# A change to a kernel

A Trainium2 kernel in Tile. Each change is traced through the code before it is run; then its result is given, and at the end why.

## The inputs

From the reference program:

~~~python
kernel_name = 'mk_adj_preln_d2_adj_512_3f3451'
def setup_inputs(seed: int = 0):
    np.random.seed(seed)
    _w = jnp.asarray
    def _rec_inputs():
        import jax
        import jax.numpy as jnp
        _gk = jax.random.key(seed)
        x = -0.0002928 + 1 * jax.random.normal(jax.random.fold_in(_gk, 1), (32, 512, 512), jnp.float32)
        _a = jax.random.bernoulli(jax.random.fold_in(_gk, 2), 0.0078125, (512, 512))
        _af = _a.astype(jnp.float32)
        adj = _af
        return x, adj
    x, adj = _rec_inputs()
    def _L0_gnn_setup():
        import jax, jax.numpy as jnp
        import numpy as np
        B, N, D, H = (4, 2048, 512, 8)
        HD = D // H
        key = jax.random.key(seed)
        ks = jax.random.split(key, 10)
        x = jax.random.normal(ks[0], (B, N, D), dtype=jnp.float32)
        adj = (jax.random.uniform(ks[1], (N, N)) < 0.1).astype(jnp.float32)
        s = 1.0 / np.sqrt(D)
        Wq = jax.random.normal(ks[2], (D, D), dtype=jnp.float32) * s
        Wk = jax.random.normal(ks[3], (D, D), dtype=jnp.float32) * s
        Wv = jax.random.normal(ks[4], (D, D), dtype=jnp.float32) * s
        Wo = jax.random.normal(ks[5], (D, D), dtype=jnp.float32) * s
        bq = jnp.zeros((D,), jnp.float32)
        bk = jnp.zeros((D,), jnp.float32)
        bv = jnp.zeros((D,), jnp.float32)
        bo = jnp.zeros((D,), jnp.float32)
        return {'x': x, 'adj': adj, 'Wq': Wq, 'bq': bq, 'Wk': Wk, 'bk': bk, 'Wv': Wv, 'bv': bv, 'Wo': Wo, 'bo': bo}
    _L0_gnn_all = _L0_gnn_setup()
    _L0_gnn_in = {k: v for k, v in _L0_gnn_all.items() if k in ('Wq', 'bq', 'Wk', 'bk', 'Wv', 'bv', 'Wo', 'bo', )}
    del _L0_gnn_all
    def _L1_gnn_setup():
        import jax, jax.numpy as jnp
        import numpy as np
        ALPHA = 0.2
        key = jax.random.key(seed)
        k0, k1, k2, k3 = jax.random.split(key, 4)
        B, N, C, F = (64, 1024, 512, 512)
        x = jax.random.normal(k0, (B, N, C), dtype=jnp.float32)
        W = jax.random.normal(k1, (C, F), dtype=jnp.float32) * (1.414 / np.sqrt(C + F))
        a = jax.random.normal(k2, (2 * F, 1), dtype=jnp.float32) * (1.414 / np.sqrt(2 * F + 1))
        beta = jnp.ones((1,), dtype=jnp.float32)
        mask = (jax.random.uniform(k3, (N, N)) < 0.3).astype(jnp.float32)
        return {'x': x, 'W': W, 'a': a, 'beta': beta, 'mask': mask}
    _L1_gnn_all = _L1_gnn_setup()
    _L1_gnn_in = {k: v for k, v in _L1_gnn_all.items() if k in ('W', 'a', 'beta', )}
    del _L1_gnn_all
    return {
        "x": x,
        "adj": adj,
        "L0_gnn_Wq": _L0_gnn_in["Wq"],
        "L0_gnn_bq": _L0_gnn_in["bq"],
        "L0_gnn_Wk": _L0_gnn_in["Wk"],
        "L0_gnn_bk": _L0_gnn_in["bk"],
        "L0_gnn_Wv": _L0_gnn_in["Wv"],
        "L0_gnn_bv": _L0_gnn_in["bv"],
        "L0_gnn_Wo": _L0_gnn_in["Wo"],
        "L0_gnn_bo": _L0_gnn_in["bo"],
        "L1_gnn_W": _L1_gnn_in["W"],
        "L1_gnn_a": _L1_gnn_in["a"],
        "L1_gnn_beta": _L1_gnn_in["beta"],
    }
~~~

## The kernel

This version passes the check below.

~~~python
from contextlib import ExitStack
import concourse.bass as bass
import concourse.tile as tile
from concourse import mybir
from concourse.bass import ts
from concourse.masks import make_identity
from concourse._compat import with_exitstack
F32 = mybir.dt.float32
BF16 = mybir.dt.bfloat16
I32 = mybir.dt.int32
AF = mybir.ActivationFunctionType
ALU = mybir.AluOpType
AX = mybir.AxisListType
BY_HAND = {
    mybir.EngineType.PE, mybir.EngineType.DVE, mybir.EngineType.Pool, mybir.EngineType.Activation,
}
P = 128
HD = 64
NEG = -1e9
EPS = 1e-5
ALPHA = 0.2
BIG = 3.0e38
VS = 2.0 ** 60
RMAX = 2.0 ** 60
H = 256
A11, A12, NA22, S1, S2, S3, S4 = range(7)
GAP = (12.0, 14.0, 28.0, 24.0)
GAPS = {0: (14.0, 1.0, 4.0, 24.0), 1: (12.0, 12.0, 2.0, 24.0)}
def product(nc, out, lhsT, rhs, start=True, stop=True, onto=False):
    for s in range(0, out.shape[0], HD):
        nc.tensor.matmul(
            out[s : s + HD], lhsT[:, s : s + HD], rhs, start=start, stop=stop, skip_group_check=onto
        )
def bcast_rows(ap, n):
    return bass.AP(tensor=ap.tensor, offset=ap.offset, ap=[[0, P], [1, n]])
@with_exitstack
def kernel_body(
    ctx: ExitStack,
    tc: tile.TileContext,
    x: bass.AP,
    adj: bass.AP,
    Wq: bass.AP,
    bq: bass.AP,
    Wk: bass.AP,
    bk: bass.AP,
    Wv: bass.AP,
    bv: bass.AP,
    Wo: bass.AP,
    bo: bass.AP,
    W: bass.AP,
    a: bass.AP,
    beta: bass.AP,
    out: bass.AP,
):
    nc = tc.nc
    B, N, D = x.shape
    T = N // P
    C = D // P
    NP = D // P
    const = ctx.enter_context(tc.tile_pool(name="const", bufs=1))
    def ctile(shape, name, dt=F32):
        return const.tile(shape, dt, name=name, tag=name)
    wq, wk, wv, wo = (ctile([P, 7, 2, H], n) for n in ("wq", "wk", "wv", "wo"))
    w1 = ctile([P, C, D], "w1")
    mhalf = ctile([P, T], "mhalf")
    nc.gpsimd.memset(mhalf, -0.5)
    ident = ctile([P, P], "ident")
    make_identity(nc, ident)
    ones = ctile([P, P], "ones")
    nc.gpsimd.memset(ones, 1.0)
    bq_c, bk_c, bv_c = ctile([P, C], "bq_c"), ctile([P, C], "bk_c"), ctile([P, C], "bv_c")
    for dst, src in ((bq_c, bq), (bk_c, bk), (bv_c, bv)):
        nc.gpsimd.dma_start(
            dst, bass.AP(tensor=src.tensor, offset=src.offset, ap=[[1, P], [P, C]]),
            allow_slow_non_contiguous=True,
        )
    beta_b = ctile([P, 1], "beta_b")
    nc.gpsimd.dma_start(beta_b, bcast_rows(beta, 1))
    adjT = ctile([P, T, N], "adjT", BF16)
    nmT = ctile([P, T, N], "nmT", BF16)
    edge8 = ctile([P, N], "edge8")
    wa1_r, wa2_r = ctile([P, D], "wa1_r"), ctile([P, D], "wa2_r")
    c_row = ctile([P, D], "c_row")
    fin = ctile([P, T, 2], "fin")
    dmax = ctile([P, 2, T], "dmax")
    rsum = ctile([P, B, NP], "rsum")
    bad = ctile([P, T], "bad")
    flag = ctile([1, 1], "flag", I32)
    dram = ctx.enter_context(tc.tile_pool(name="dram", bufs=2, space=bass.MemoryType.DRAM))
    def as_row(dst, col, name, mix=False):
        d = dram.tile([N], F32, name=f"row_{name}", tag="row")
        if mix:
            nc.sync.dma_start(d.rearrange("(p t) -> p t", t=T), col)
        else:
            nc.sync.dma_start(d.rearrange("(t p) -> p t", p=P), col, allow_slow_non_contiguous=True)
        nc.sync.dma_start(dst, d.unsqueeze(0).to_broadcast([P, N]))
    def mixed(ap):
        return ap.rearrange("p (q t) -> p t q", t=T)
    nc.vector.memset(fin, 0.0)
    nc.vector.memset(dmax, 0.0)
    fast = ExitStack()
    work = fast.enter_context(tc.tile_pool(name="work", bufs=2))
    psum = fast.enter_context(tc.tile_pool(name="psum", bufs=1, space=bass.MemoryType.PSUM))
    def wtile(shape, name, tag, bufs, dt=F32):
        return work.tile(shape, dt, name=name, tag=tag, bufs=bufs)
    clock = {"pe": 0.0, "dve": 0.0}
    spare, ends = [], []
    def run_spare(i):
        _, ready, cost, fn, _ = spare.pop(i)
        clock["dve"] = max(clock["dve"], ready) + cost
        fn()
    def pe(us):
        clock["pe"] += us
        till = clock["pe"] + 0.4
        while True:
            due = [i for i, (_, t, _) in enumerate(ends) if t <= till]
            fits = [
                (by, i) for i, (_, t, cost, _, by) in enumerate(spare)
                if max(clock["dve"], t) + cost <= till
            ]
            if due:
                ends.pop(due[0])[2]()
            elif fits:
                run_spare(min(fits)[1])
            else:
                return
    def dve(us):
        clock["dve"] = max(clock["dve"], clock["pe"]) + us
    def later(key, wait, by, cost, fn):
        now = max(clock["dve"], clock["pe"])
        spare.append((key, now + wait, cost, fn, now + by))
    def then(key, fn, wait=0.0):
        ends.append((key, clock["dve"] + wait, fn))
    def need(key):
        if any(e[0] == key for e in spare + ends):
            need_(key)
            clock["pe"] = max(clock["pe"], clock["dve"])
    def need_(key):
        while True:
            mine = [i for i, e in enumerate(ends) if e[0] == key]
            todo = [i for i, e in enumerate(spare) if e[0] == key]
            if mine:
                ends.pop(mine[0])[2]()
            elif todo:
                run_spare(todo[0])
            else:
                return
    adj_sb = []
    def load_adj():
        for t in range(T):
            r = wtile([P, N], f"adj_{t}", "at", 4)
            nc.sync.dma_start(r, adj.rearrange("(p t) k -> t p k", t=T)[t])
            adj_sb.append(r)
    def edges():
        e0 = wtile([P, T], "e0", "e0", 1)
        for t in range(T):
            nc.vector.tensor_reduce(e0[:, t : t + 1], adj_sb[t], axis=AX.X, op=ALU.max)
        nc.vector.tensor_scalar(e0, e0, 0.0, HD ** -0.5, op0=ALU.not_equal, op1=ALU.mult)
        as_row(edge8, e0, "e0", mix=True)
    def masks():
        for k, tag in enumerate(("x", "po", "pd", "s")):
            p = psum.tile([P, N], F32, name=f"pa_{k}", tag=tag)
            for t in range(T):
                nc.tensor.transpose(p[:, ts(t, P)], adj_sb[t][:, ts(k, P)], ident)
            nc.scalar.copy(
                adjT[:, k, :].rearrange("p (l t h) -> p t h l", t=T, h=T),
                p.rearrange("p (t h l) -> p t h l", t=T, h=T),
            )
        def mask(k):
            m = wtile([P, N], f"m_{k}", "y", 3)
            nc.vector.tensor_scalar(m, edge8, -(HD ** 0.5), 1.0, op0=ALU.mult, op1=ALU.add)
            m_ = m.rearrange("p (t q) -> p t q", t=T)
            nc.vector.tensor_tensor(m_, mixed(adjT[:, k, :]), m_, op=ALU.max)
            nc.vector.tensor_scalar(nmT[:, k, :], m, -NEG, NEG, op0=ALU.mult, op1=ALU.add)
        def other(t):
            sq = wtile([P, N], f"sq_{t}", "y", 3)
            nc.vector.scalar_tensor_tensor(sq, adj_sb[t], -1.0, adj_sb[t], op0=ALU.add, op1=ALU.mult)
            nc.vector.tensor_reduce(
                bad[:, t : t + 1], sq, axis=AX.X, op=ALU.max, apply_absolute_value=True
            )
        for k in range(T):
            later("nm", 1.0, 5.0, 1.9, lambda k=k: mask(k))
        for t in range(T):
            later("bad", 1.0, 200.0, 1.4, lambda t=t: other(t))
    def load_blocks(w, ap, name, queue):
        a21 = wtile([P, 2, H], f"a21_{name}", "hn", 4)
        for dst, r, c in ((w[:, A11], 0, 0), (w[:, NA22], 1, 1), (a21, 0, 1), (w[:, A12], 1, 0)):
            queue.dma_start(dst, ap[ts(r, H), ts(c, H)].rearrange("(c p) f -> p c f", p=P))
        return a21
    def combine(eng, w, a21, scale=None):
        if scale is not None:
            for t in (w[:, A11], w[:, A12], w[:, NA22], a21):
                eng.tensor_scalar(t, t, scale, 1.0, op0=ALU.mult, op1=ALU.mult)
        eng.tensor_tensor(w[:, S1], a21, w[:, NA22], op=ALU.add)
        eng.tensor_tensor(w[:, S2], w[:, S1], w[:, A11], op=ALU.subtract)
        eng.tensor_tensor(w[:, S3], w[:, A11], a21, op=ALU.subtract)
        eng.tensor_tensor(w[:, S4], w[:, A12], w[:, S2], op=ALU.subtract)
        eng.tensor_scalar(w[:, NA22], w[:, NA22], -1.0, 1.0, op0=ALU.mult, op1=ALU.mult)
    def value_row(a21, bvr):
        nc.gpsimd.dma_start(c_row, bcast_rows(bo, D))
        p = psum.tile([P, D], F32, name="pc", tag="x")
        for c in range(C):
            for o, blocks in enumerate(((wo[:, A11], wo[:, A12]), (a21, wo[:, NA22]))):
                product(
                    nc, p[:, ts(o, H)], bvr[:, c, :], blocks[c // 2][:, c % 2, :],
                    start=c == 0 and o == 0, stop=c == C - 1 and o == 1,
                )
        nc.vector.tensor_add(c_row, c_row, p)
        combine(nc.gpsimd, wo, a21)
    def row_constants():
        wa = wtile([P, 2, C], "wa", "wa", 1)
        def dot(g, c, ar):
            scr = wtile([P, D], f"scr_{g}_{c}", "y", 3)
            nc.vector.tensor_tensor_reduce(
                scr, w1[:, c, :], ar, 1.0, 0.0,
                op0=ALU.mult, op1=ALU.add, accum_out=wa[:, g, c : c + 1],
            )
            if c == C - 1:
                as_row((wa1_r, wa2_r)[g], wa[:, g, :], f"wa{g}")
        for g in range(2):
            ar = wtile([P, D], f"a_{g}", "s1", 1)
            nc.sync.dma_start(ar, bass.AP(tensor=a.tensor, offset=a.offset + g * D, ap=[[0, P], [1, D]]))
            for c in range(C):
                later("wa", 4.0, 60.0, 0.75, lambda g=g, c=c, ar=ar: dot(g, c, ar))
    def stats(src, name, mv):
        st = wtile([P, 6], f"st_{name}", "st", 4)
        nc.vector.bn_stats(st, src)
        nc.vector.bn_aggr(mv, st)
    def root(rstd, mv):
        nc.vector.tensor_scalar_add(rstd, mv[:, :, 1], EPS)
        nc.gpsimd.tensor_tensor(rstd, rstd, mhalf[:, : rstd.shape[1]], op=ALU.pow)
    def load(b):
        xs = []
        for t in range(T):
            r = wtile([P, D], f"x_{b}_{t}", "x", 4)
            (nc.scalar if b == 0 and t % 2 else nc.sync).dma_start(r, x[b, ts(t, P), :])
            xs.append(r)
        return xs
    def norm0(b, xs, wait=30.0, more=10.0):
        mv = wtile([P, T, 2], f"mv0_{b}", "mv0", 2)
        rstd = wtile([P, T], f"rs0_{b}", "rs0", 2)
        def first(t):
            stats(xs[t], f"a{b}_{t}", mv[:, t, :])
            n = T if b else 2
            if (t + 1) % n == 0:
                root(rstd[:, t + 1 - n : t + 1], mv[:, t + 1 - n : t + 1, :])
                for u in range(t + 1 - n, t + 1):
                    later(("x", b), more, more + 5.0, 0.55, lambda u=u: second(u))
        def second(t):
            nc.vector.tensor_scalar(
                xs[t], xs[t], mv[:, t, 0:1], rstd[:, t : t + 1], op0=ALU.subtract, op1=ALU.mult
            )
        for t in range(T):
            later(("x", b), wait, wait + 20.0, 0.95, lambda t=t: first(t))
    def pair(b, name, p, tag, bufs):
        return wtile([P, 2, N], f"{name}_{b}_{p}", tag, bufs)
    def block(pairs, k):
        i, j = divmod(k, 2)
        return pairs[i][:, :, ts(j, H)]
    def combos(b, name, pairs):
        b11, b12, b21, b22 = (block(pairs, k) for k in range(4))
        t2, t3 = (wtile([P, 2, H], f"{name}{i}_{b}", "T", 5) for i in (2, 3))
        nc.gpsimd.tensor_tensor(t3, b22, b12, op=ALU.subtract)
        nc.gpsimd.tensor_tensor(b12, b12, b11, op=ALU.subtract)
        nc.gpsimd.tensor_tensor(t2, b22, b12, op=ALU.subtract)
        return {"b11": b11, "b21": b21, "b22": b22, "t1": b12, "t2": t2, "t3": t3}
    def first_combo(b, name, pair0, eng):
        t1 = wtile([P, 2, H], f"{name}1_{b}", "T", 5)
        eng.tensor_tensor(t1, pair0[:, :, H:], pair0[:, :, :H], op=ALU.subtract)
        return t1
    def other_combos(b, name, pairs, t1):
        b11, b12, b21, b22 = (block(pairs, k) for k in range(4))
        t2, t3 = (wtile([P, 2, H], f"{name}{i}_{b}", "T", 5) for i in (2, 3))
        nc.gpsimd.tensor_tensor(t2, b22, t1, op=ALU.subtract)
        nc.gpsimd.tensor_tensor(t3, b22, b12, op=ALU.subtract)
        return {"b11": b11, "b21": b21, "b22": b22, "t1": t1, "t2": t2, "t3": t3}
    def fourth(b, name, B):
        B["t4"] = wtile([P, 2, H], f"{name}4_{b}", "T", 5)
        nc.gpsimd.tensor_tensor(B["t4"], B["t2"], B["b21"], op=ALU.subtract)
    def turn(b, st):
        xs = st["x"]
        need(("x", b))
        h = [pair(b, "hT", i, "hP", 2) for i in range(2)]
        def turned(p, c):
            for t in range(T):
                nc.tensor.transpose(p[:, ts(t, P)], xs[t][:, ts(c, P)], ident)
        for c, tag in ((2, "po"), (3, "qz")):
            p = psum.tile([P, 1 if c == 2 else 2, N], F32, name=f"pn{c}_{b}", tag=tag)[:, 0, :]
            turned(p, c)
            nc.scalar.activation(h[1][:, c - 2, :], p, AF.Relu)
        p = psum.tile([P, 2, N], F32, name=f"pn0_{b}", tag="s")
        for c in range(2):
            turned(p[:, c, :], c)
        nc.scalar.activation(h[0], p, AF.Relu)
        pe(2.4)
        st["h"] = h
    def seven(name, w, B, tokens, one, two, scale=1.0, more=None):
        def times(p, a, bl, start, onto=False):
            for m in range(2):
                for c in range(2):
                    wb, hb = w[:, a, c, :], B[bl][:, c, :]
                    lhsT, rhs = (hb, wb) if tokens else (wb, hb)
                    product(
                        nc, p[:, ts(m, H)], lhsT[:, ts(m, P)], rhs,
                        start=start and m == 0 and c == 0, stop=m == 1 and c == 1, onto=onto,
                    )
            pe(1.73)
        def tile1(tag):
            return psum.tile([P, N], F32, name=f"{tag}_{name}", tag=tag)
        x_ = tile1("x")
        times(x_, A11, "b11", True)
        y_ = tile1("y")
        nc.scalar.copy(y_, x_)
        yield
        qz = psum.tile([P, 2, N], F32, name=f"qz_{name}", tag="qz")
        z_ = qz[:, 1, :]
        times(qz[:, 0, :], S1, "t1", True)
        q_ = wtile([P, N], f"q5_{name}", "q5", 1)
        nc.scalar.activation(q_, qz[:, 0, :], AF.Copy, scale=scale)
        if more:
            more(q_)
        yield
        times(y_, S2, "t2", False, onto=True)
        nc.scalar.copy(z_, y_)
        yield
        times(x_, A12, "b21", False, onto=True)
        one(0, 0, x_)
        yield
        times(z_, S3, "t3", False, onto=True)
        two(1, 1, z_, q_)
        yield
        times(y_, S4, "b22", False, onto=True)
        two(0, 1, y_, q_)
        yield
        times(z_, NA22, "t4", False, onto=True)
        one(1, 0, z_)
    def halves(p):
        return p[:, 0:H], p[:, H:]
    def proj_q(b, st):
        q = st["qT"] = [wtile([P, N], f"qT_{b}_{f}", "qT", 4) for f in range(C)]
        def one(i, k, p):
            for m, ph in enumerate(halves(p)):
                f = 2 * i + m
                nc.vector.scalar_tensor_tensor(
                    q[f][:, ts(k, H)], ph, bq_c[:, f : f + 1], edge8[:, ts(k, H)],
                    op0=ALU.add, op1=ALU.mult,
                )
                dve(0.4)
        def two(i, k, p, r):
            for m, (ph, rh) in enumerate(zip(halves(p), halves(r))):
                f = 2 * i + m
                qh = q[f][:, ts(k, H)]
                nc.vector.scalar_tensor_tensor(
                    qh, ph, bq_c[:, f : f + 1], rh, op0=ALU.add, op1=ALU.add
                )
                dve(0.4)
                nc.gpsimd.tensor_tensor(qh, qh, edge8[:, ts(k, H)], op=ALU.mult)
        return seven(f"q{b}", wq, st["hT"], False, one, two)
    def proj_k(b, st):
        kT = st["kT"] = [wtile([P, N], f"kT_{b}_{f}", "kT", 4) for f in range(C)]
        def one(i, k, p):
            for m, ph in enumerate(halves(p)):
                f = 2 * i + m
                nc.scalar.activation(
                    kT[f][:, ts(k, H)], ph, AF.Identity, bias=bk_c[:, f : f + 1]
                )
        def two(i, k, p, r):
            for m, (ph, rh) in enumerate(zip(halves(p), halves(r))):
                f = 2 * i + m
                nc.vector.scalar_tensor_tensor(
                    kT[f][:, ts(k, H)], ph, bk_c[:, f : f + 1], rh, op0=ALU.add, op1=ALU.add
                )
                dve(0.4)
        return seven(f"k{b}", wk, st["hT"], False, one, two)
    def quarter(p):
        return p.rearrange("p (t f) -> p t f", t=2)
    def proj_v(b, st):
        v = st["v"] = [pair(b, "v", i, "vP", 2) for i in range(2)]
        def one(i, k, p):
            nc.scalar.copy(v[k][:, :, ts(i, H)], quarter(p))
        def two(i, k, p, r):
            nc.vector.tensor_tensor(v[k][:, :, ts(i, H)], quarter(p), quarter(r), op=ALU.add)
            dve(0.75)
        return seven(f"v{b}", wv, st["hT"], True, one, two)
    held, finished = [], set()
    def release():
        while held:
            held.pop(0)()
    def gap(b, j):
        return GAPS.get(b, GAP)[j]
    def scores(b, j, k, st, tag):
        if tag == "xy":
            ps = [psum.tile([P, N], F32, name=f"ps{s}_{b}_{j}_{k}", tag=tag[s]) for s in range(2)]
        else:
            p = psum.tile([P, 2, N], F32, name=f"ps_{b}_{j}_{k}", tag=tag)
            ps = [p[:, s, :] for s in range(2)]
        for s in range(2):
            rows = slice(s * HD, (s + 1) * HD)
            nc.tensor.matmul(
                ps[s], st["kT"][j][rows, ts(k, P)], st["qT"][j][rows, :], start=True, stop=True
            )
        pe(0.87)
        e = wtile([P, 2, N], f"e_{b}_{j}_{k}", "e", 4)
        if tag == "xy":
            for s in range(2):
                nc.vector.tensor_tensor(e[:, s, :], ps[s], nmT[:, k, :], op=ALU.add)
            dve(1.38)
        else:
            nc.vector.tensor_tensor(
                e, p, nmT[:, k, :].unsqueeze(1).to_broadcast([P, 2, N]), op=ALU.add
            )
            dve(1.2)
        st["e"][j].append(e)
        early = b == 0 and j < 2
        def total(k, e):
            if k == 1:
                st["es"][j] = wtile([P, 2, N], f"es_{b}_{j}", "es", 1)
            one, es = (st["e"][j][0] if k == 1 else st["es"][j]), st["es"][j]
            (nc.gpsimd if early else nc.vector).tensor_tensor(es, one, e, op=ALU.add)
        def rest():
            nc.scalar.activation(e, e, AF.Exp)
            if k and early:
                total(k, e)
            elif k:
                held.append(lambda: later(
                    "es", 2.2 if k < T - 1 else 1.2, gap(b, j) - 6.0 + k, 1.2, lambda: total(k, e)
                ))
                if ((b, j - 1) if j else (b - 1, NP - 1)) in finished or (b, j) == (0, 0):
                    release()
        if k < T - 1:
            rest()
        else:
            then("e", rest)
    def values(b, j, st):
        need("e")
        need("es")
        po = st["po"] = psum.tile([P, N], F32, name=f"po_{b}_{j}", tag="po")
        e, v = st["e"][j], st["v"]
        for k in range(T):
            for s in range(2):
                nc.tensor.matmul(
                    po[s * HD : (s + 1) * HD, :],
                    v[k // 2][:, k % 2, (2 * j + s) * HD : (2 * j + s + 1) * HD],
                    e[k][:, s, :], start=k == 0, stop=k == T - 1,
                )
        pe(3.5)
        if j % 2 == 0:
            st["o"].append(pair(b, "oT", j // 2, "oP", 3))
        nc.scalar.copy(st["o"][j // 2][:, j % 2, :], po)
    def finish(b, j, st):
        need("rd")
        pd = psum.tile([P, N], F32, name=f"pd_{b}_{j}", tag="pd")
        for s in range(2):
            nc.tensor.matmul(
                pd[s * HD : (s + 1) * HD, :], ones[:, :HD], st["es"][j][:, s, :], start=True, stop=True
            )
        pe(0.95)
        o = st["o"][j // 2][:, j % 2, :]
        rd = wtile([P, N], f"rd_{b}_{j}", "rd", 1)
        def divide(k):
            nc.vector.reciprocal(rd[:, ts(k, H)], pd[:, ts(k, H)])
            if k:
                then("rd", rest)
        def rest():
            junk = wtile([P, N], f"rj_{b}_{j}", "rj", 1, BF16)
            nc.scalar.activation(junk, rd, AF.Copy, accum_out=rsum[:, b, j : j + 1])
            nc.gpsimd.tensor_tensor(o, o, rd, op=ALU.mult)
        finished.add((b, j))
        release()
        for k in range(2):
            later("rd", 0.0, gap(b, (j + 1) % NP) + 3.0, 1.7, lambda k=k: divide(k))
    def residual(b, st, i, tag="x1", bufs=3):
        r = pair(b, "x1", i, tag, bufs)
        nc.sync.dma_start(r, x[b, ts(i, H), :].rearrange("(t p) f -> p t f", p=P))
        for t in range(2):
            nc.gpsimd.tensor_tensor(r[:, t, :], r[:, t, :], c_row, op=ALU.add)
        st["x1"].append(r)
    def out_proj(b, st):
        x1 = st["x1"]
        st["mv"] = wtile([P, T, 2], f"mv1_{b}", "mv1", 2)
        st["s12"] = wtile([P, 2, T], f"s12_{b}", "s12", 2)
        st["hn"] = [None] * T
        def add(i, k, p):
            r = x1[k][:, :, ts(i, H)]
            nc.vector.scalar_tensor_tensor(r, quarter(p), 1.0 / VS, r, op0=ALU.mult, op1=ALU.add)
            dve(0.75)
        def one(i, k, p):
            add(i, k, p)
            if i == 1:
                norm1(b, st, (0, 1))
        def two(i, k, p, r):
            add(i, k, p)
            if i == 0:
                norm1(b, st, (2, 3))
        def more(q_):
            for i in (1, 0):
                r = x1[1][:, :, ts(i, H)]
                nc.gpsimd.tensor_tensor(r, r, quarter(q_), op=ALU.add)
        return seven(f"w{b}", wo, st["oT"], True, one, two, 1.0 / VS, more)
    def norm1(b, st, rows):
        key = ("hn", b)
        mv = st["mv"][:, rows[0] : rows[-1] + 1, :]
        rstd = wtile([P, 2], f"rs1_{b}_{rows[0]}", "rs1", 2)
        def first(i):
            t = rows[i]
            stats(st["x1"][t // 2][:, t % 2, :], f"b{b}_{t}", mv[:, i, :])
            if i:
                root(rstd, mv)
                later(key, 2.5, 6.0, 0.4, second)
        def second():
            nb = wtile([P, 2], f"nb_{b}_{rows[0]}", "nb", 2)
            nc.vector.scalar_tensor_tensor(nb, mv[:, :, 0], -1.0, rstd, op0=ALU.mult, op1=ALU.mult)
            def rest(i):
                t = rows[i]
                hn = wtile([P, D], f"hn_{b}_{t}", "hn" if b < B - 1 else "x", 4)
                nc.scalar.activation(
                    hn, st["x1"][t // 2][:, t % 2, :], AF.Relu,
                    bias=nb[:, i : i + 1], scale=rstd[:, i : i + 1],
                )
                st["hn"][t] = hn
                for g, r in ((0, wa1_r), (1, wa2_r)):
                    later(key, 1.2, 10.0, 0.8, lambda t=t, g=g, r=r: third(t, g, r))
            for i in range(2):
                then(key, lambda i=i: rest(i), 1.8 * i)
        def third(t, g, r):
            scr = wtile([P, D], f"scr_{b}_{t}_{g}", "y", 3)
            nc.vector.tensor_tensor_reduce(
                scr, st["hn"][t], r, 1.0, 0.0, op0=ALU.mult, op1=ALU.add,
                accum_out=st["s12"][:, g, t : t + 1],
            )
            st["dots"] += 1
            if st["dots"] == 2 * T:
                logits(b, st)
        for i in range(2):
            later(key, 0.0, 6.0, 0.95, lambda i=i: first(i))
    def logits(b, st):
        s12 = st["s12"]
        row = wtile([P, N], f"s1_{b}", "s1", 1)
        as_row(row, s12[:, 0, :], f"s1_{b}", mix=True)
        def start(k):
            z = wtile([P, N], f"at_{b}_{k}", "at" if b < B - 1 else "qT", 4)
            nc.vector.scalar_tensor_tensor(
                z, row, s12[:, 1, k : k + 1], adjT[:, k, :], op0=ALU.add, op1=ALU.mult
            )
            nc.vector.scalar_tensor_tensor(z, z, ALPHA, z, op0=ALU.mult, op1=ALU.max)
            st["at"].append(z)
            def rest():
                nc.scalar.activation(z, z, AF.Exp)
                if k:
                    later(("at", b), 1.0, 8.0, 0.75, total)
            def total():
                if k == 1:
                    st["as"] = wtile([P, N], f"as_{b}", "as", 1)
                nc.vector.tensor_tensor(st["as"], st["at"][0] if k == 1 else st["as"], z, op=ALU.add)
            then(("at", b), rest)
        for k in range(T):
            later(("at", b), 4.5, 20.0, 1.5, lambda k=k: start(k))
    def diagonal(b, st):
        need(("hn", b))
        need(("at", b))
        pd = psum.tile([P, T, HD], F32, name=f"pe_{b}", tag="x")
        for t in range(T):
            product(nc, pd[:, t, :], mixed(st["as"])[:, t, :], ones[:, :HD], start=True, stop=True)
        pe(0.25)
        bd = wtile([P, T], f"bd_{b}", "bd", 2)
        nc.vector.tensor_scalar(bd, pd[:, :, 0], beta_b, 1.0, op0=ALU.mult, op1=ALU.mult)
        rd = wtile([P, T], f"rd1_{b}", "rd1", 2)
        nc.vector.reciprocal(rd, pd[:, :, 0])
        st["rd1"] = rd
        for k in range(T):
            d = mixed(st["at"][k])[:, k, :]
            nc.vector.scalar_tensor_tensor(d, ident, bd[:, k : k + 1], d, op0=ALU.mult, op1=ALU.add)
        dve(2.0)
        nc.vector.scalar_tensor_tensor(fin, st["mv"], 0.0, fin, op0=ALU.mult, op1=ALU.add)
        nc.vector.tensor_tensor(dmax[:, 0, :], dmax[:, 0, :], pd[:, :, 0], op=ALU.max)
        nc.vector.tensor_tensor(dmax[:, 1, :], dmax[:, 1, :], rd, op=ALU.max)
    def gather(b, c, st):
        p = psum.tile([P, N], F32, name=f"pg_{b}_{c}", tag="xy"[c % 2])
        for k in range(T):
            product(
                nc, p, st["hn"][k][:, ts(c, P)], st["at"][k], start=k == 0, stop=k == T - 1
            )
        pe(3.43)
        if c % 2 == 0:
            st["g"].append(pair(b, "gT", c // 2, "hP", 2))
        g = st["g"][c // 2][:, c % 2, :]
        nc.scalar.copy(g.rearrange("p (t q) -> p t q", t=T), mixed(p))
        st["gT"].append(g)
    def final(b, t, st):
        p = psum.tile([P, D], F32, name=f"py_{b}_{t}", tag="xy"[t % 2])
        for c in range(C):
            product(
                nc, p, st["gT"][c][:, ts(t, P)], w1[:, c, :], start=c == 0, stop=c == C - 1
            )
        pe(3.43)
        r = st["rd1"][:, t : t + 1]
        y = wtile([P, D], f"y_{b}_{t}", "y", 3)
        nc.scalar.activation(y, p, AF.Exp, scale=r)
        nc.vector.tensor_scalar(y, y, 1.0, -1.0, op0=ALU.min, op1=ALU.add)
        nc.vector.scalar_tensor_tensor(y, p, r, y, op0=ALU.mult, op1=ALU.max)
        dve(1.9)
        nc.gpsimd.tensor_tensor(y, y, st["x1"][t // 2][:, t % 2, :], op=ALU.add)
        nc.sync.dma_start(out[b, ts(t, P), :], y)
    states = {}
    def new_state(b):
        states[b] = {
            "x": load(b), "e": [[] for _ in range(NP)], "es": {}, "o": [], "x1": [], "at": [], "g": [], "gT": [],
            "dots": 0,
        }
        norm0(b, states[b]["x"], *((70.0, 4.0) if b > 2 else (20.0, 4.0) if b > 1 else (6.0, 2.0)))
    def unit(b, j):
        s = states.get(b)
        done = (b, j - 1) if j else (b - 1, NP - 1)
        if done[0] in states:
            values(*done, states[done[0]])
        if s is not None and j < NP:
            for k, tag in enumerate(("s", "xy", "qz", "s")):
                scores(b, j, k, s, tag)
    def denominators(b, j):
        done = (b, j - 1) if j else (b - 1, NP - 1)
        if done[0] in states:
            finish(*done, states[done[0]])
    def step(b):
        cur, nxt = states.get(b), states.get(b + 1)
        prev, old = states.get(b - 1), states.get(b - 2)
        def run(pieces):
            for _ in pieces:
                pass
        def V():
            run(proj_v(b, cur))
        def G(cs=range(C)):
            for c in cs:
                gather(b - 2, c, old)
        def Y(ts_=range(T)):
            for t in ts_:
                final(b - 2, t, old)
        def turned():
            turn(b + 1, nxt)
            if b + 2 < B:
                new_state(b + 2)
        def W():
            need("wa")
            need("bad")
            fourth(b - 1, "uT", prev["oT"])
            run(out_proj(b - 1, prev))
            if b == B:
                need_(("hn", b - 1))
        def H_():
            nxt["hT"] = combos(b + 1, "tT", nxt["h"])
        def K():
            fourth(b + 1, "tT", nxt["hT"])
            run(proj_k(b + 1, nxt))
        def U():
            need("rd")
            if b == B:
                prev["oT"] = other_combos(b - 1, "uT", prev["o"], prev["t1"])
            else:
                prev["oT"] = combos(b - 1, "uT", prev["o"])
        def T1():
            cur["t1"] = first_combo(b, "uT", cur["o"][0], nc.gpsimd)
        parts = {
            "V": V, "D": lambda: diagonal(b - 2, old), "G": G, "Y": Y, "N": turned, "W": W,
            "g": lambda: G((0, 1)), "h": lambda: G((2, 3)), "y": lambda: Y((0, 1)), "z": lambda: Y((2, 3)),
            "K": K, "U": U, "H": H_, "r": lambda: residual(b - 1, prev, 0),
            "t": T1, "s": lambda: residual(b, cur, 0), "J": judge,
            "R": lambda: residual(b - 1, prev, 1, *(("e", 4) if b == B else ())),
            "Q": lambda: run(proj_q(b + 1, nxt)),
            "c": lambda: value_row(ao, bvr), "w": row_constants,
        }
        order = {
            0: "0.VNH1.2c.3wK.Q", 1: "0.VUrR1.W2.NH3K.Q", B - 1: "0.VDU1.rGyRW2.z3.st", B: "0DgR.UWhY",
            B + 1: "DGJY",
        }.get(b, "0.VDU1.G2.rYNRWH3.KQ")
        unit_ = 0
        for part in order:
            if part.isdigit():
                unit_ = int(part)
                unit(b, unit_)
            elif part == ".":
                denominators(b, unit_)
            else:
                parts[part]()
        states.pop(b - 2, None)
    def judge():
        ok = wtile([P, T, 6], "ok", "ok", 1)
        nc.vector.tensor_scalar(ok[:, :, 0:2], fin, 0.0, 1.0, op0=ALU.is_equal, op1=ALU.mult)
        nc.vector.tensor_scalar(
            ok[:, :, 2:4], dmax.rearrange("p g t -> p t g"), RMAX, 1.0, op0=ALU.is_le, op1=ALU.mult
        )
        nc.vector.tensor_scalar(ok[:, :, 4], bad, 0.0, 1.0, op0=ALU.is_equal, op1=ALU.mult)
        rm = wtile([P, NP], "rm", "rm", 1)
        nc.vector.tensor_reduce(rm, rsum.rearrange("p b j -> p j b"), axis=AX.X, op=ALU.max)
        nc.vector.tensor_scalar(ok[:, :, 5], rm, RMAX, 1.0, op0=ALU.is_le, op1=ALU.mult)
        okm = wtile([P, 1], "okm", "okm", 1)
        nc.vector.tensor_reduce(okm, ok, axis=AX.XY, op=ALU.min)
        p = psum.tile([1, 1], F32, name="pok", tag="s")
        nc.tensor.matmul(p, okm, ones[:, 0:1], start=True, stop=True)
        nc.vector.tensor_scalar(flag, p, P - 0.5, 1.0, op0=ALU.is_lt, op1=ALU.mult)
    with tc.manual_schedule(engines=BY_HAND):
        nc.scalar.activation(bad, mhalf, AF.Exp)
        new_state(0)
        ak = load_blocks(wk, Wk, "k", nc.scalar)
        load_adj()
        aq = load_blocks(wq, Wq, "q", nc.sync)
        bvr = wtile([P, C, P], "bvr", "as", 1)
        y_ = psum.tile([P, N], F32, name="y_first", tag="y")
        qz = psum.tile([P, 2, N], F32, name="qz_first", tag="qz")
        for _ in range(4):
            for p in (y_, qz[:, 0, :], qz[:, 1, :]):
                for t in range(T):
                    product(nc, p[:, ts(t, P)], ones, ident, start=t == 0, stop=t == T - 1)
        need(("x", 0))
        combine(nc.vector, wk, ak)
        turn(0, states[0])
        t1 = first_combo(0, "tT", states[0]["h"][0], nc.vector)
        states[0]["hT"] = other_combos(0, "tT", states[0]["h"], t1)
        fourth(0, "tT", states[0]["hT"])
        edges()
        nc.vector.tensor_copy(bvr, bv_c.unsqueeze(2).to_broadcast([P, C, P]))
        combine(nc.gpsimd, wq, aq)
        for _ in proj_k(0, states[0]):
            pass
        av = load_blocks(wv, Wv, "v", nc.sync)
        new_state(1)
        ao = load_blocks(wo, Wo, "o", nc.sync)
        nc.sync.dma_start(w1, W.rearrange("(c p) f -> p c f", p=P))
        masks()
        combine(nc.gpsimd, wv, av, VS)
        for _ in proj_q(0, states[0]):
            pass
        need("nm")
        for b in range(B + 2):
            step(b)
    fast.close()
    again = nc.values_load(flag[0:1, 0:1], min_val=0, max_val=1,
                           skip_runtime_bounds_check_because="a comparison")
    with tc.If(again > 0):
        general_path(
            tc, x, adj, out, beta_b, ident, mhalf,
            ((wq, Wq), (wk, Wk), (wv, Wv), (wo, Wo)), w1, (bq_c, bk_c), (bv, bo, a),
        )
def general_path(tc, x, adj, out, beta_b, ident, mhalf, weights, w1, cols, rows):
    nc = tc.nc
    B, N, D = x.shape
    T = N // P
    C = D // P
    plain = []
    for w, ap in weights:
        w = w.rearrange("p a c f -> p (a c f)")[:, : C * D].rearrange("p (c f) -> p c f", c=C)
        nc.sync.dma_start(w, ap.rearrange("(c p) f -> p c f", p=P))
        plain.append(w)
    wq, wk, wv, wo = plain
    bq_c, bk_c = cols
    with ExitStack() as ctx:
        work = ctx.enter_context(tc.tile_pool(name="gwork", bufs=1))
        psum = ctx.enter_context(tc.tile_pool(name="gpsum", bufs=1, space=bass.MemoryType.PSUM))
        def wt(shape, name):
            return work.tile(shape, F32, name="g_" + name, tag="g_" + name)
        def pt(shape, name):
            return psum.tile(shape, F32, name="g_" + name, tag="g_p" + name[:2])
        bv_b, bo_b = wt([P, D], "bv"), wt([P, D], "bo")
        nc.sync.dma_start(bv_b, bcast_rows(rows[0], D))
        nc.sync.dma_start(bo_b, bcast_rows(rows[1], D))
        adj_sb, nmask = wt([P, T, N], "adj"), wt([P, T, N], "nmask")
        nc.sync.dma_start(adj_sb, adj.rearrange("(t p) k -> p t k", p=P))
        nc.vector.tensor_scalar(nmask, adj_sb, -1.0, 1.0, op0=ALU.mult, op1=ALU.add)
        nc.vector.tensor_scalar_mul(nmask, nmask, NEG)
        wa, wa2 = wt([P, 2, C], "wa"), wt([P, C, P], "wa2")
        scr = wt([P, D], "scr")
        for g in range(2):
            ar = wt([P, D], f"ar{g}")
            nc.sync.dma_start(ar, bass.AP(tensor=rows[2].tensor, offset=rows[2].offset + g * D, ap=[[0, P], [1, D]]))
            for c in range(C):
                nc.vector.tensor_tensor_reduce(
                    scr, w1[:, c, :], ar, 1.0, 0.0,
                    op0=ALU.mult, op1=ALU.add, accum_out=wa[:, g, c : c + 1],
                )
        for c in range(C):
            nc.vector.tensor_copy(wa2[:, c, :], wa[:, 1, c : c + 1].to_broadcast([P, P]))
        xt, xn, hT = wt([P, T, D], "x"), wt([P, T, D], "xn"), wt([P, C, N], "hT")
        qT, kT, v = wt([P, C, N], "qT"), wt([P, C, N], "kT"), wt([P, T, D], "v")
        pr, prT, oT = wt([P, T, N], "pr"), wt([P, T, N], "prT"), wt([P, C, N], "oT")
        mv, rstd, st = wt([P, T, 2], "mv"), wt([P, T], "rstd"), wt([P, 6], "st")
        mx, den, s1 = wt([P, T], "mx"), wt([P, T], "den"), wt([P, T], "s1")
        def norm_relu_T():
            for t in range(T):
                nc.vector.bn_stats(st, xt[:, t, :])
                nc.vector.bn_aggr(mv[:, t, :], st)
            nc.vector.tensor_scalar_add(rstd, mv[:, :, 1], EPS)
            nc.gpsimd.tensor_tensor(rstd, rstd, mhalf, op=ALU.pow)
            for t in range(T):
                nc.vector.tensor_scalar(
                    xn[:, t, :], xt[:, t, :], mv[:, t, 0:1], rstd[:, t : t + 1],
                    op0=ALU.subtract, op1=ALU.mult,
                )
            turned(xn, hT, AF.Relu)
        def turned(src, dst, func):
            for k in range(T):
                p = pt([P, N], "tr")
                for t in range(T):
                    nc.tensor.transpose(p[:, ts(t, P)], src[:, t, ts(k, P)], ident)
                nc.scalar.activation(dst[:, k, :], p, func)
        def tok(lhs, w, t):
            p = pt([P, D], "mm")
            for c in range(C):
                nc.tensor.matmul(p, lhs[:, c, ts(t, P)], w[:, c, :], start=c == 0, stop=c == C - 1)
            return p
        with tc.For_i(0, B, 1) as b:
            xb = x[bass.ds(b, 1)].rearrange("o (t p) d -> p (o t) d", p=P)
            nc.sync.dma_start(xt, xb)
            norm_relu_T()
            for f in range(C):
                for w, bias, dst in ((wq, bq_c, qT), (wk, bk_c, kT)):
                    p = pt([P, N], "mm")
                    for c in range(C):
                        nc.tensor.matmul(p, w[:, c, ts(f, P)], hT[:, c, :], start=c == 0, stop=c == C - 1)
                    scale = HD ** -0.5 if dst is qT else 1.0
                    nc.vector.tensor_scalar(
                        dst[:, f, :], p, bias[:, f : f + 1], scale, op0=ALU.add, op1=ALU.mult
                    )
            for t in range(T):
                p = tok(hT, wv, t)
                nc.vector.tensor_add(v[:, t, :], p, bv_b)
            for h in range(D // HD):
                j, s = divmod(h, 2)
                head = slice(s * HD, (s + 1) * HD)
                for t in range(T):
                    p = pt([P, N], "sc")
                    nc.tensor.matmul(p, qT[head, j, ts(t, P)], kT[head, j, :], start=True, stop=True)
                    nc.vector.tensor_tensor_reduce(
                        pr[:, t, :], p, nmask[:, t, :], -1.0, BIG,
                        op0=ALU.add, op1=ALU.min, accum_out=mx[:, t : t + 1],
                    )
                    nc.scalar.activation(
                        pr[:, t, :], pr[:, t, :], AF.Exp, bias=mx[:, t : t + 1], scale=-1.0,
                        accum_out=den[:, t : t + 1],
                    )
                    nc.vector.reciprocal(den[:, t : t + 1], den[:, t : t + 1])
                    nc.vector.tensor_scalar(
                        pr[:, t, :], pr[:, t, :], den[:, t : t + 1], 1.0, op0=ALU.mult, op1=ALU.mult
                    )
                turned(pr, prT, AF.Copy)
                p = pt([P, N], "o")
                for k in range(T):
                    nc.tensor.matmul(
                        p[head, :], v[:, k, ts(h, HD)], prT[:, k, :], start=k == 0, stop=k == T - 1
                    )
                nc.scalar.copy(oT[head, j, :], p[head, :])
            for t in range(T):
                p = tok(oT, wo, t)
                nc.vector.tensor_add(xt[:, t, :], xt[:, t, :], bo_b)
                nc.vector.tensor_add(xt[:, t, :], p, xt[:, t, :])
            norm_relu_T()
            ps2 = pt([P, N], "s2")
            for c in range(C):
                nc.tensor.matmul(ps2, wa2[:, c, :], hT[:, c, :], start=c == 0, stop=c == C - 1)
            for t in range(T):
                p = pt([P, 1], "sc")
                for c in range(C):
                    nc.tensor.matmul(p, hT[:, c, ts(t, P)], wa[:, 0, c : c + 1], start=c == 0, stop=c == C - 1)
                nc.vector.tensor_copy(s1[:, t : t + 1], p)
            for t in range(T):
                e = pr[:, t, :]
                nc.scalar.activation(e, ps2, AF.Identity, bias=s1[:, t : t + 1])
                nc.vector.scalar_tensor_tensor(e, e, ALPHA, e, op0=ALU.mult, op1=ALU.max)
                nc.vector.tensor_tensor_reduce(
                    e, e, adj_sb[:, t, :], 1.0, -BIG,
                    op0=ALU.mult, op1=ALU.max, accum_out=mx[:, t : t + 1],
                )
                nc.vector.tensor_scalar_mul(mx[:, t : t + 1], mx[:, t : t + 1], -1.0)
                nc.scalar.activation(
                    e, e, AF.Exp, bias=mx[:, t : t + 1], accum_out=den[:, t : t + 1]
                )
                nc.vector.reciprocal(den[:, t : t + 1], den[:, t : t + 1])
                p = tok(hT, w1, t)
                nc.scalar.copy(v[:, t, :], p)
            turned(pr, prT, AF.Copy)
            for t in range(T):
                p = pt([P, D], "o")
                for k in range(T):
                    nc.tensor.matmul(p, prT[:, k, ts(t, P)], v[:, k, :], start=k == 0, stop=k == T - 1)
                nc.vector.tensor_scalar(
                    xn[:, t, :], v[:, t, :], beta_b, 1.0, op0=ALU.mult, op1=ALU.mult
                )
                y = xn[:, t, :]
                nc.vector.scalar_tensor_tensor(
                    y, p, den[:, t : t + 1], y, op0=ALU.mult, op1=ALU.add
                )
                nc.vector.tensor_scalar_min(scr, y, 0.0)
                nc.scalar.activation(scr, scr, AF.Exp)
                nc.vector.scalar_tensor_tensor(y, y, 0.0, xt[:, t, :], op0=ALU.max, op1=ALU.add)
                nc.vector.scalar_tensor_tensor(y, scr, -1.0, y, op0=ALU.add, op1=ALU.add)
            nc.sync.dma_start(out[bass.ds(b, 1)].rearrange("o (t p) d -> p (o t) d", p=P), xn)
_INS = [
    "x", "adj", "L0_gnn_Wq", "L0_gnn_bq", "L0_gnn_Wk", "L0_gnn_bk", "L0_gnn_Wv", "L0_gnn_bv",
    "L0_gnn_Wo", "L0_gnn_bo", "L1_gnn_W", "L1_gnn_a", "L1_gnn_beta",
]
_OUTS = [((32, 512, 512), "float32")]
def kernel(**inputs):
    import numpy as _np
    import concourse.bacc as _bacc
    import concourse.tile as _tile
    from concourse import mybir as _mybir
    from concourse.bass_utils import run_bass_kernel_spmd as _run
    nc = _bacc.Bacc("TRN2", target_bir_lowering=False, num_devices=1)
    arrays, args = {}, []
    for name in _INS:
        a = _np.ascontiguousarray(inputs[name])
        arrays[f"in_{name}_dram"] = a
        args.append(nc.dram_tensor(f"in_{name}_dram", a.shape, _mybir.dt.from_np(a.dtype), kind="ExternalInput").ap())
    for i, (shape, dtype) in enumerate(_OUTS):
        dt = _mybir.dt.from_np(_np.dtype(dtype))
        args.append(nc.dram_tensor(f"out_{i}_dram", shape, dt, kind="ExternalOutput").ap())
    with _tile.TileContext(nc) as tc:
        kernel_body(tc, *args)
    r = _run(nc, [arrays], core_ids=[0])
    got = tuple(r.results[0][f"out_{i}_dram"] for i in range(len(_OUTS)))
    return got[0]
~~~

## The check

Each version is built for the chip and then run in the instruction-level simulator with its race detector on. The run must end, and the outputs must be finite and agree with the reference within bounds. A version can fail by a data race, a semaphore race, a deadlock, NaN or inf, wrong values, a read of memory that it has not written, or a refusal by the build. The simulator fills memory that was never written with NaN and refuses most reads of bytes that still belong to an earlier tile. Tile gives a tile its slot at its first write; tiles of one tag take their slots in the order in which the code first writes them, while other ready work may be reordered; a deadlock over slots is found when the kernel is built.

## Change 1, to the kernel above

~~~diff
--- before.py
+++ after.py
@@ -104,6 +104,7 @@
     def wtile(shape, name, tag, bufs, dt=F32):
         return work.tile(shape, dt, name=name, tag=tag, bufs=bufs)
     clock = {"pe": 0.0, "dve": 0.0}
+    at_ends = [True]
     spare, ends = [], []
     def run_spare(i):
         _, ready, cost, fn, _ = spare.pop(i)
@@ -132,10 +133,11 @@
     def then(key, fn, wait=0.0):
         ends.append((key, clock["dve"] + wait, fn))
     def need(key):
-        if any(e[0] == key for e in spare + ends):
-            need_(key)
+        waits = at_ends[0] and key not in ("e", "es") and any(e[0] == key for e in spare + ends)
+        run_all(key)
+        if waits:
             clock["pe"] = max(clock["pe"], clock["dve"])
-    def need_(key):
+    def run_all(key):
         while True:
             mine = [i for i, e in enumerate(ends) if e[0] == key]
             todo = [i for i, e in enumerate(spare) if e[0] == key]
@@ -149,23 +151,25 @@
     def load_adj():
         for t in range(T):
             r = wtile([P, N], f"adj_{t}", "at", 4)
-            nc.sync.dma_start(r, adj.rearrange("(p t) k -> t p k", t=T)[t])
+            nc.sync.dma_start(r, adj[ts(t, P), :])
             adj_sb.append(r)
+    def turn_adj(k):
+        p = psum.tile([P, N], F32, name=f"pa_{k}", tag=("po", "pd", "s")[k % 3])
+        for t in range(T):
+            nc.tensor.transpose(p[:, ts(t, P)], adj_sb[t][:, ts(k, P)], ident)
+        nc.scalar.copy(mixed(adjT[:, k, :]), p.rearrange("p (t q) -> p t q", t=T))
+        pe(0.5)
     def edges():
-        e0 = wtile([P, T], "e0", "e0", 1)
-        for t in range(T):
-            nc.vector.tensor_reduce(e0[:, t : t + 1], adj_sb[t], axis=AX.X, op=ALU.max)
-        nc.vector.tensor_scalar(e0, e0, 0.0, HD ** -0.5, op0=ALU.not_equal, op1=ALU.mult)
-        as_row(edge8, e0, "e0", mix=True)
+        one = wtile([P, P], "one", "rj", 1, BF16)
+        nc.vector.memset(one, 1.0)
+        p = psum.tile([P, N], F32, name="pe8", tag="pd")
+        for k in range(T):
+            nc.tensor.matmul(p, one, adjT[:, k, :], start=k == 0, stop=k == T - 1)
+        nc.vector.tensor_scalar(
+            edge8.rearrange("p (t q) -> p t q", t=T), mixed(p), 0.0, HD ** -0.5,
+            op0=ALU.not_equal, op1=ALU.mult,
+        )
     def masks():
-        for k, tag in enumerate(("x", "po", "pd", "s")):
-            p = psum.tile([P, N], F32, name=f"pa_{k}", tag=tag)
-            for t in range(T):
-                nc.tensor.transpose(p[:, ts(t, P)], adj_sb[t][:, ts(k, P)], ident)
-            nc.scalar.copy(
-                adjT[:, k, :].rearrange("p (l t h) -> p t h l", t=T, h=T),
-                p.rearrange("p (t h l) -> p t h l", t=T, h=T),
-            )
         def mask(k):
             m = wtile([P, N], f"m_{k}", "y", 3)
             nc.vector.tensor_scalar(m, edge8, -(HD ** 0.5), 1.0, op0=ALU.mult, op1=ALU.add)
@@ -179,9 +183,10 @@
                 bad[:, t : t + 1], sq, axis=AX.X, op=ALU.max, apply_absolute_value=True
             )
         for k in range(T):
-            later("nm", 1.0, 5.0, 1.9, lambda k=k: mask(k))
+            mask(k)
+            dve(1.9)
         for t in range(T):
-            later("bad", 1.0, 200.0, 1.4, lambda t=t: other(t))
+            later("bad", 45.0, 200.0, 1.4, lambda t=t: other(t))
     def load_blocks(w, ap, name, queue):
         a21 = wtile([P, 2, H], f"a21_{name}", "hn", 4)
         for dst, r, c in ((w[:, A11], 0, 0), (w[:, NA22], 1, 1), (a21, 0, 1), (w[:, A12], 1, 0)):
@@ -411,7 +416,7 @@
             )
             dve(1.2)
         st["e"][j].append(e)
-        early = b == 0 and j < 2
+        early = (b, j) == (0, 1)
         def total(k, e):
             if k == 1:
                 st["es"][j] = wtile([P, 2, N], f"es_{b}_{j}", "es", 1)
@@ -425,7 +430,7 @@
                 held.append(lambda: later(
                     "es", 2.2 if k < T - 1 else 1.2, gap(b, j) - 6.0 + k, 1.2, lambda: total(k, e)
                 ))
-                if ((b, j - 1) if j else (b - 1, NP - 1)) in finished or (b, j) == (0, 0):
+                if b > 1 or ((b, j - 1) if j else (b - 1, NP - 1)) in finished or (b, j) == (0, 0):
                     release()
         if k < T - 1:
             rest()
@@ -631,9 +636,9 @@
         def G(cs=range(C)):
             for c in cs:
                 gather(b - 2, c, old)
-        def Y(ts_=range(T)):
+        def Y(ts_=range(T), g=b - 2):
             for t in ts_:
-                final(b - 2, t, old)
+                final(g, t, states[g])
         def turned():
             turn(b + 1, nxt)
             if b + 2 < B:
@@ -643,8 +648,6 @@
             need("bad")
             fourth(b - 1, "uT", prev["oT"])
             run(out_proj(b - 1, prev))
-            if b == B:
-                need_(("hn", b - 1))
         def H_():
             nxt["hT"] = combos(b + 1, "tT", nxt["h"])
         def K():
@@ -660,18 +663,19 @@
             cur["t1"] = first_combo(b, "uT", cur["o"][0], nc.gpsimd)
         parts = {
             "V": V, "D": lambda: diagonal(b - 2, old), "G": G, "Y": Y, "N": turned, "W": W,
-            "g": lambda: G((0, 1)), "h": lambda: G((2, 3)), "y": lambda: Y((0, 1)), "z": lambda: Y((2, 3)),
-            "K": K, "U": U, "H": H_, "r": lambda: residual(b - 1, prev, 0),
-            "t": T1, "s": lambda: residual(b, cur, 0), "J": judge,
+            "g": lambda: G((0, 1)), "h": lambda: G((2, 3)), "y": lambda: Y((0, 1)), "z": lambda: Y((2, 3), b - 3),
+            "K": K, "U": U, "H": H_, "r": lambda: residual(b - 1, prev, 0, *(("e", 4) if b == B else ())),
+            "t": T1, "J": judge,
             "R": lambda: residual(b - 1, prev, 1, *(("e", 4) if b == B else ())),
             "Q": lambda: run(proj_q(b + 1, nxt)),
             "c": lambda: value_row(ao, bvr), "w": row_constants,
         }
         order = {
-            0: "0.VNH1.2c.3wK.Q", 1: "0.VUrR1.W2.NH3K.Q", B - 1: "0.VDU1.rGyRW2.z3.st", B: "0DgR.UWhY",
+            0: "0.V1.NH2c.3wK.Q", 1: "0.VUrR1.W2.NH3K.Q", B - 1: "0.VDU1.rG2.yRW3.t", B: "0z.rRDgUWhY",
             B + 1: "DGJY",
         }.get(b, "0.VDU1.G2.rYNRWH3.KQ")
         unit_ = 0
+        at_ends[0] = b < 2 or b >= B - 1
         for part in order:
             if part.isdigit():
                 unit_ = int(part)
@@ -680,7 +684,7 @@
                 denominators(b, unit_)
             else:
                 parts[part]()
-        states.pop(b - 2, None)
+        states.pop(b - 3, None)
     def judge():
         ok = wtile([P, T, 6], "ok", "ok", 1)
         nc.vector.tensor_scalar(ok[:, :, 0:2], fin, 0.0, 1.0, op0=ALU.is_equal, op1=ALU.mult)
@@ -715,20 +719,20 @@
         t1 = first_combo(0, "tT", states[0]["h"][0], nc.vector)
         states[0]["hT"] = other_combos(0, "tT", states[0]["h"], t1)
         fourth(0, "tT", states[0]["hT"])
-        edges()
         nc.vector.tensor_copy(bvr, bv_c.unsqueeze(2).to_broadcast([P, C, P]))
         combine(nc.gpsimd, wq, aq)
-        for _ in proj_k(0, states[0]):
-            pass
+        for i, _ in enumerate(proj_k(0, states[0])):
+            if 0 < i < T + 1:
+                turn_adj(i - 1)
         av = load_blocks(wv, Wv, "v", nc.sync)
         new_state(1)
         ao = load_blocks(wo, Wo, "o", nc.sync)
         nc.sync.dma_start(w1, W.rearrange("(c p) f -> p c f", p=P))
+        edges()
         masks()
         combine(nc.gpsimd, wv, av, VS)
         for _ in proj_q(0, states[0]):
             pass
-        need("nm")
         for b in range(B + 2):
             step(b)
     fast.close()
~~~

### Trace

1. Hunks in order.
 - `at_ends`, `need`, `run_all`: whether the planner's PE clock is lifted.
 - `load_adj`, `turn_adj`, `edges`, `masks`: adjacency row order, edge8 by matmul (PSUM po/pd/s, tag "rj"), masks emitted at once, "bad" delayed.
 - `early` and the `b > 1` release: which engine sums es (tag "es", one slot), and when.
 - `Y`, `z`, `r`, `s`, `order`, `states.pop`: last-steps order, tags x1, e, hP.
 - Setup: `turn_adj` inside proj_k; `need("nm")` gone.

2. Does adjT keep its layout? Before, psum column (t,h,l) held node 4(32h+l)+t = 128h+4l+t and went to position 16l+4t+h. With q = 4l+t that is position 4q+h for node 128h+q. Now column (t,q) holds node 128t+q, and `mixed(adjT[:, k, :])` puts it at 4q+t. This is the same map, so mask, logits and gather still agree.

3. edge8: `nc.tensor.matmul(p, one, adjT[:, k, :], start=k == 0, stop=k == T - 1)` sums adj[node, :] over 4×128 columns into all 128 partitions. Operands are both bf16, the output is one fp32 bank, and the 0/1 sums are exact. `mixed(p)` to "(t q)" restores node order. `one` is memset before use and takes the "rj" slot, which is larger. The vector instruction has one PSUM input. Proj_k does not read edge8; `edges()` precedes masks and proj_q.

4. Does turn_adj disturb open accumulations? Indices 1..4 give k = 0..3 with tags po, pd, s, po; proj_k holds x, y and qz. The PSUM page of the Trainium skill confines clearing to the bank written, and two live tiles do not share one. The second po waits for the scalar copy of k=0, already emitted. Nothing collides.

5. "bad" now may run late, holding adj_sb in tag "at". The next writer is logits(0), reached through out_proj(0) in W, and W has `need("bad")` first. nmT is complete before step 0 because `mask(k)` is direct.

6. need: is any work skipped? `run_all(key)` is unconditional; only the clock lift is conditional. The removed `need_(("hn", b - 1))` at step 32 leaves hn_31 to pe() or to diagonal(31), which calls `need(("hn", b))`, triggering logits, and then `need(("at", b))`. hn_31 lives in tag x, at_31 in qT, while gather(30) still reads tags hn and at, so the overlap is harmless.

7. es has one slot. With `b > 1` can total(1) of (b,j) be emitted before finish(b,j-1) reads the old es, making DVE wait on a PE matmul placed later? Let the PE clock be p at k=1. `dve(1.38)` sets dve ≥ p+1.38, so the item is ready at ≥ p+3.58 and ends at ≥ p+4.78. The pe calls of k=2 and k=3 reach till = p+1.27 and p+2.14. Neither fits. In orders for b ≥ 2 every digit with scores is followed by "." ("0.", "1.", "2.", "3."), and finish emits its matmul before `pe(0.95)`. `need("rd")` runs only rd items. The old es is complete through `need("es")` in values. So the write follows the read in code.

8. For b = 0 and 1 the items stay held. "2c.", "3wK." and "3K." release inside finish after its matmul. Could total(3), with wait 1.2, precede total(1), with wait 2.2, and miss st["es"][j]? Take release time R. If k=3's rest ran at pe = R+d, d ≥ -0.4, its end is at least R+max(d,0)+2.4, while the next 1.73 step gives till R+d+2.13 and the one after R+d+3.86 ≥ R+3.46, where total(1) (R+3.4) also fits and has the smaller `by`. If all three were held, dve is at most about 0.4 ahead after the pe in finish, with the same result. Where values comes first, `todo[0]` is k=1.

9. (0,1) stays early: gpsimd writes es_0_1 at k=1 before finish(0,0). It waits for the pd matmul. PE reaches that after scores k=2,3, whose PSUM needs only earlier ScalarE copies and DVE adds; e slots are freed by values(0,0) and by total(0,0), now on DVE and emitted by `need("es")`. Nothing in that chain needs gpsimd, so no cycle forms.

10. Step 0 `"0.V1.NH2c.3wK.Q"`: turn(1) writes hP after V, the last reader of h_0. Four T tiles of batch 0 also end at V. K still follows unit 3, so the kT slots free.

11. Last steps. Step 31: r takes the third x1 slot (29_0, 29_1, 30_0); y runs final(29,0/1), freeing 29_0; then R takes it. W precedes unit 3, so oT_31_1 finds an oP slot. Step 32: z runs `final(29, 2/3)` from states[29], kept because step 31 pops 28. gT_29 is in hP with no N in step 31, and g comes after z. rd1 has two slots, for 29 and 30.

12. At step 32 r and R both use tag e with four slots and the same [P,2,N] shape, after values(31,3) consumed the e tiles. They append index 0 then 1. t at step 31 sets t1 after finish(31,2) has drained rd(31,1) by `need("rd")`; U at step 32 drains rd(31,3). as_31 is written after D read as_30.

13. Weighing: no fault stands. The riskiest access is the early-released es write against the pd matmul; `dve(1.38)` plus wait 2.2, with "." after every scoring unit, closes it. Residual doubt lies in the planner's clocks. The forecast is a pass.

Verdict before the run: it passes the check (chance of passing: 88 in 100).

### Result

The version passed the check. It also gave the right result on a Trainium2 chip.

## Why change 1 passed

A near version deadlocked:

~~~text
DeadlockException: Deadlock detected!
Tile oT_31_1_23985 (needed by I-23986, InstTensorCopy from kernel.py::454) is waiting for a slot of tag 'oP' of pool 'work' (bufs=3); all of that tag's slots are held by oT_30_0_23062, oT_30_1_23409, oT_31_0_23810.
Tile x1_31_0_24079 (needed by I-24080, InstDMACopy from kernel.py::479) is waiting for a slot of tag 'e' of pool 'work' (bufs=4); all of that tag's slots are held by e_31_3_0_23990, e_31_3_1_23997, e_31_3_2_24004, e_31_3_3_24010.
If the tiles on a line above must be live at the same time, raise bufs= for their tag or give some of them another tag.
  line 925, in kernel: with _tile.TileContext(nc) as tc:
~~~

From that version to this one:

~~~diff
--- before.py
+++ after.py
@@ -649,11 +649,4 @@
             fourth(b - 1, "uT", prev["oT"])
             run(out_proj(b - 1, prev))
-        def W1():
-            fourth(b - 2, "uT", old["oT"])
-            old["pieces"] = out_proj(b - 2, old)
-            for _ in range(3):
-                next(old["pieces"])
-        def W2():
-            run(old["pieces"])
         def H_():
             nxt["hT"] = combos(b + 1, "tT", nxt["h"])
@@ -671,5 +664,5 @@
         parts = {
             "V": V, "D": lambda: diagonal(b - 2, old), "G": G, "Y": Y, "N": turned, "W": W,
-            "(": W1, ")": W2, "y": lambda: Y((0, 1)), "z": lambda: Y((2, 3), b - 3),
+            "g": lambda: G((0, 1)), "h": lambda: G((2, 3)), "y": lambda: Y((0, 1)), "z": lambda: Y((2, 3), b - 3),
             "K": K, "U": U, "H": H_, "r": lambda: residual(b - 1, prev, 0, *(("e", 4) if b == B else ())),
             "t": T1, "J": judge,
@@ -679,5 +672,5 @@
         }
         order = {
-            0: "0.V1.NH2c.3wK.Q", 1: "0.VUrR1.W2.NH3K.Q", B - 1: "0.VDU1.rG2.yR3.t", B: "0(rR.)UWzDGY",
+            0: "0.V1.NH2c.3wK.Q", 1: "0.VUrR1.W2.NH3K.Q", B - 1: "0.VDU1.rG2.yRW3.t", B: "0z.rRDgUWhY",
             B + 1: "DGJY",
         }.get(b, "0.VDU1.G2.rYNRWH3.KQ")
~~~

The easiest break is tag `oP` (bufs=3) at batch 31. `values` makes a pair only when `j % 2 == 0`, so oT_31_1 is first written inside unit 3 of step 31, with oT_30_0, oT_30_1 and oT_31_0 holding the slots. It is therefore safe here if `out_proj(30)`, run by `W`, has read the batch-30 pairs earlier in code.

This version's step 31 is `"0.VDU1.rG2.yRW3.t"`: `W` stands before `3`, so a slot frees.

The near version's `"0.VDU1.rG2.yR3.t"` has no `W`. Its batch-30 output projection starts only at `(` in step 32, behind unit 0's `values(31, 3)`. The message names oT_31_1 waiting on exactly those three tiles. Likely closing of the cycle: the ScalarE copy into oT_31_1 is stuck, so po_31_2 is not released, so PE cannot start po_31_3, and the matmuls that would free oT_30_0 stand behind it. The second line follows: x1_31_0 needs an `e` slot, and e_31_3_0 to e_31_3_3 are read by that same blocked `values(31, 3)`.

The deciding rule, that inside `tc.manual_schedule(engines=BY_HAND)` each listed engine issues its instructions in the order in which the code writes them, so that reads which would free a slot cannot pass a blocked instruction on their engine, supports the likely cycle, and the builder's message fits it.

The trace in hindsight. Step 11 decided it: "W precedes unit 3, so oT_31_1 finds an oP slot" is the line the near version lacks. Step 13 ranked the es write higher, though the step 7 figures recount correctly (p+4.78 against p+1.27 and p+2.14).

Step 8 is false in "For b = 0 and 1 the items stay held": `(b, j) == (0, 0)` releases that unit at once, and (0,1) is `early` and never enters `held`. Only (0,2), (0,3) and batch 1's four units can stay held.

The pass settles step 8's doubt whether total(3) could precede total(1), and the planner-clock doubt in step 13, for this schedule.

To carry over. When a projection is moved across score units in an unrolled pipeline's last steps, count the slots of the tag it reads at the next tile's first write, and check that the oldest tile's last reader stands earlier in code.
